# A change to a kernel

A Trainium2 kernel in Tile for eight cores. Each change is traced through the code before it is run; then its result is given, and at the end why.

## The inputs

From the reference program:

~~~python
kernel_name = 'mk_seq_postln_d1_jaxref_r8_83b021'
~~~

The reference program's inputs, by name, type and shape, before any split over the cores:

~~~text
L0_attn_embeddings: bfloat16 [8, 512, 128]
L0_attn_W_Q: bfloat16 [128, 128]
L0_attn_W_K: bfloat16 [128, 128]
L0_attn_W_V: bfloat16 [128, 128]
L0_ffn_gate_w: bfloat16 [128, 8]
L0_ffn_gate_b: bfloat16 [8]
L0_ffn_w1: bfloat16 [8, 128, 512]
L0_ffn_b1: bfloat16 [8, 512]
L0_ffn_w2: bfloat16 [8, 512, 128]
L0_ffn_b2: bfloat16 [8, 128]
L0_ffn_ln_g: bfloat16 [128]
L0_ffn_ln_b: bfloat16 [128]
~~~

## The kernel

This version passes the check below.

~~~python
import concourse.bass as bass
import concourse.tile as tile
from concourse import mybir
from concourse.libnrt import (
    PhysicalAddress,
    get_dma_mask_from_physical,
    logical_to_physical_core_id,
)
F32 = mybir.dt.float32
BF16 = mybir.dt.bfloat16
ALU = mybir.AluOpType
ACT = mybir.ActivationFunctionType
AX = mybir.AxisListType
ET = mybir.EngineType
NEG = -1.0e30
EPS = 1e-5
TEMP = 0.9
def input_shard_spec():
    return {"L0_attn_embeddings": (("core_a", "core_b", "hbm"), None, None)}
def _bcast(ap, parts):
    a = ap.unsqueeze(0)
    return a.broadcast_to([parts, *a.shape[1:]])
def kernel(tc, ins, outs):
    nc = tc.nc
    V, S, T, G = nc.vector, nc.scalar, nc.tensor, nc.gpsimd
    emb = ins["L0_attn_embeddings"]
    out = outs[0]
    scale = 1.0 / float(128.0) ** 0.5
    with (
        tc.sbuf_pool(name="const", bufs=1) as cp,
        tc.sbuf_pool(name="work", bufs=4) as wk,
        tc.sbuf_pool(name="hid", bufs=3) as hp,
        tc.psum_pool(name="ps", bufs=1) as ps,
    ):
        uid = [0]
        def bank(n):
            uid[0] += 1
            return ps.tile([128, 512], F32, name=f"b{uid[0]}", offset=2048 * n)
        def bankh(n):
            uid[0] += 1
            return ps.tile([128, 1024], BF16, name=f"b{uid[0]}", offset=2048 * n)
        def big(n):
            uid[0] += 1
            return ps.tile([128, 2, 512], F32, name=f"b{uid[0]}", offset=4096 * n)
        x_sb = cp.tile([128, 4, 128], BF16, name="x_sb")
        wq = cp.tile([128, 128], BF16, name="wq")
        wk_ = cp.tile([128, 128], BF16, name="wk")
        wva = cp.tile([128, 144], BF16, name="wva")
        gw = cp.tile([128, 8], BF16, name="gw")
        gb = cp.tile([1, 8], BF16, name="gb")
        w1 = cp.tile([128, 8, 512], BF16, name="w1")
        w1p = cp.tile([128, 8, 512], BF16, name="w1p")
        w2 = cp.tile([128, 8, 4, 128], BF16, name="w2")
        b2 = cp.tile([16, 2, 128], BF16, name="b2")
        lng = cp.tile([128, 128], BF16, name="lng")
        lnb = cp.tile([128, 128], BF16, name="lnb")
        w1d = ins["L0_ffn_w1"]
        w2d = ins["L0_ffn_w2"]
        def load_w1(es):
            nc.sync.dma_start(out=w1[:, es], in_=w1d[es].rearrange("e d f -> d e f"))
        def load_w2(es):
            nc.sync.dma_start(out=w2[:, es], in_=w2d[es].rearrange("e (p q) d -> p e q d", q=4))
        V.memset(b2[:], 0.0)
        nc.sync.dma_start(out=x_sb[:], in_=emb[0].rearrange("(c p) d -> p c d", p=128))
        nc.sync.dma_start(out=wq[:], in_=ins["L0_attn_W_Q"][:, :])
        nc.sync.dma_start(out=wk_[:], in_=ins["L0_attn_W_K"][:, :])
        nc.sync.dma_start(out=wva[:, 0:128], in_=ins["L0_attn_W_V"][:, :])
        nc.sync.dma_start(out=gw[:], in_=ins["L0_ffn_gate_w"][:, :])
        load_w1(slice(0, 2))
        nc.sync.dma_start(out=gb[:], in_=ins["L0_ffn_gate_b"][:].unsqueeze(0))
        load_w1(slice(2, 4))
        nc.sync.dma_start(out=w1p[127:128].rearrange("o e f -> o (e f)"),
                          in_=ins["L0_ffn_b1"][:, :].rearrange("e f -> (e f)").unsqueeze(0))
        load_w2(slice(0, 2))
        load_w1(slice(4, 8))
        load_w2(slice(2, 4))
        load_w2(slice(4, 8))
        for k in range(2):
            nc.sync.dma_start(out=b2[8 * k:8 * k + 8, k], in_=ins["L0_ffn_b2"][:, :])
        nc.sync.dma_start(out=lnb[:], in_=_bcast(ins["L0_ffn_ln_b"][:], 128))
        nc.sync.dma_start(out=lng[:], in_=_bcast(ins["L0_ffn_ln_g"][:], 128))
        gath = [cp.tile([128, 7, 128], BF16, name=f"gath{c}") for c in range(4)]
        groups = [list(range(8))]
        with (
            tc.collective(replica_groups=groups, shared_outs=[g[:] for g in gath], sems=4) as cc,
            tc.manual_schedule(engines={ET.PE, ET.Activation, ET.DVE, ET.Pool}),
        ):
            recv = cc.sems
            negones = cp.tile([128, 128], BF16, name="negones")
            V.memset(negones[:], -1.0)
            ident = cp.tile([128, 128], BF16, name="ident")
            V.memset(ident[:], 0.0)
            dummy = cp.tile([128, 1], F32, name="dummy")
            V.memset(dummy[:], 0.0)
            S.activation(dummy[:], dummy[:], ACT.Exp)
            G.affine_select(out=ident[:], in_=ident[:], compare_op=ALU.not_equal, fill=1.0,
                            base=0, pattern=[[-1, 128]], channel_multiplier=1)
            wide = negones[:].unsqueeze(1).broadcast_to([128, 2, 128])
            wt = bank(7)
            def warm(k):
                for _ in range(k):
                    T.matmul(wt[:, 0:256].rearrange("p (a b) -> p a b", b=128), negones[:], wide)
            warm(10)
            maskq = cp.tile([128, 128], BF16, name="maskq")
            V.memset(maskq[:], 0.0)
            G.affine_select(out=maskq[:], in_=maskq[:], compare_op=ALU.is_ge, fill=NEG,
                            base=0, pattern=[[-1, 128]], channel_multiplier=1)
            maskk = cp.tile([128, 128], BF16, name="maskk")
            V.memset(maskk[:], 0.0)
            G.affine_select(out=maskk[:], in_=maskk[:], compare_op=ALU.is_ge, fill=NEG,
                            base=0, pattern=[[1, 128]], channel_multiplier=-1)
            a0 = cp.tile([128, 128], BF16, name="a0")
            G.affine_select(out=a0[:], in_=ident[:], compare_op=ALU.not_equal, fill=-1.0,
                            base=-127, pattern=[[0, 128]], channel_multiplier=1)
            ones = cp.tile([128, 128], BF16, name="ones")
            V.memset(ones[:], 1.0)
            mhalf = cp.tile([128, 1], F32, name="mhalf")
            V.memset(mhalf[:], -0.5)
            va = cp.tile([128, 4, 137], BF16, name="va")
            V.memset(va[:, :, 136:137], 1.0)
            x1b = cp.tile([128, 4, 128], BF16, name="x1b")
            V.memset(x1b[:, :, 127:128], 1.0)
            tieb = cp.tile([128, 8], F32, name="tieb")
            for e in range(8):
                V.memset(tieb[:, e:e + 1], -1e-6 * e)
            xt = cp.tile([128, 512], BF16, name="xt")
            qt = cp.tile([128, 512], BF16, name="qt")
            kt = cp.tile([128, 512], BF16, name="kt")
            for a in range(2):
                xt_ps = bankh(a)
                hs = slice(a * 256, a * 256 + 256)
                for b in range(2):
                    T.transpose(xt_ps[:, b * 128:(b + 1) * 128], x_sb[:, 2 * a + b, :], ident[:])
                (V.tensor_copy if a == 0 else S.copy)(xt[:, hs], xt_ps[:, 0:256])
            warm(2)
            for a in range(2):
                hs = slice(a * 256, a * 256 + 256)
                q_ps = bank(2 + 2 * a)
                T.matmul(q_ps[:, 0:256], wq[:], xt[:, hs])
                S.copy(qt[:, hs], q_ps[:, 0:256])
                k_ps = bank(3 + 2 * a)
                T.matmul(k_ps[:, 0:256], wk_[:], xt[:, hs])
                V.tensor_copy(kt[:, hs], k_ps[:, 0:256])
            xe = cp.tile([128, 4, 136], F32, name="xe")
            G.tensor_copy(xe[:, :, 0:128], x_sb[:])
            sp = [None] * 4
            m = [wk.tile([128, 1], F32, name="m") for _ in range(4)]
            dg = [wk.tile([128, 128], BF16, name="dg") for _ in range(4)]
            pt = [wk.tile([128, 512], BF16, name="pt") for _ in range(4)]
            def qi(i):
                return qt[:, i * 128:(i + 1) * 128]
            def s_mm(i):
                n = (i + 1) * 128
                T.matmul(sp[i][0], qi(i), kt[:, 0:n], start=True, stop=False)
                T.matmul(sp[i][0][:, n - 128:n], ident[:], maskq[:], start=False, stop=True)
            def s_max(i):
                V.reduce_max(m[i][:], sp[i][0], axis=AX.X)
                V.tensor_scalar(dg[i][:], ident[:], m[i][:], None, ALU.mult)
            def st_mm(i):
                st = sp[i][1]
                for j in range(i + 1):
                    sj = st[:, j * 128:(j + 1) * 128]
                    T.matmul(sj, kt[:, j * 128:(j + 1) * 128], qi(i), start=True, stop=False)
                    if j == i:
                        T.matmul(sj, ident[:], maskk[:], start=False, stop=False)
                    T.matmul(sj, negones[:], dg[i][:], start=False, stop=True)
            def exps(i):
                S.activation(pt[i][:, 0:(i + 1) * 128], sp[i][1], ACT.Exp, scale=scale)
            def prep(e, wp):
                T.matmul(wp, a0[:], w1[:, e, :])
            def prep_out(e, wp):
                S.copy(w1p[0:127, e, :], wp[0:127])
            def s_bank(n, i):
                return bank(n)[:, 0:(i + 1) * 128]
            def prep1(e, n):
                wp = bank(n)
                prep(e, wp[:])
                prep_out(e, wp[:])
            wvt_ps = bankh(6)
            T.transpose(wvt_ps[:, 0:128], wva[:, 0:128], ident[:])
            wvt = cp.tile([128, 128], BF16, name="wvt")
            S.copy(wvt[:], wvt_ps[:, 0:128])
            G.tensor_copy(wva[:, 136:144], gw[:])
            sp[0] = (s_bank(0, 0), s_bank(4, 0))
            sp[1] = (s_bank(1, 1), s_bank(5, 1))
            s_mm(0)
            s_max(0)
            s_mm(1)
            s_max(1)
            sm_ps = bank(6)
            T.matmul(sm_ps[:, 0:8], wvt[:], gw[:])
            T.matmul(sm_ps[:, 8:16], ones[:], gw[:])
            T.matmul(sm_ps[:, 16:24], ones[0:1, :], gb[:])
            S.copy(wva[:, 128:136], sm_ps[:, 0:8])
            csgb = cp.tile([128, 16], F32, name="csgb")
            S.copy(csgb[:], sm_ps[:, 8:24])
            G.tensor_tensor(csgb[:, 8:16], csgb[:, 8:16], tieb[:], ALU.add)
            sp[2] = (s_bank(2, 2), s_bank(0, 2))
            s_mm(2)
            s_max(2)
            st_mm(0)
            exps(0)
            sp[3] = (s_bank(3, 3), s_bank(1, 3))
            s_mm(3)
            def vproj(a):
                v_ps = bank(6 + a)
                for b in range(2):
                    c = 2 * a + b
                    T.matmul(v_ps[:, b * 144:b * 144 + 144], xt[:, c * 128:(c + 1) * 128], wva[:])
                v3 = v_ps[:, 0:288].rearrange("p (b n) -> p b n", b=2)
                S.copy(va[:, 2 * a:2 * a + 2, 0:136], v3[:, :, 0:136])
                S.copy(xe[:, 2 * a:2 * a + 2, 128:136], v3[:, :, 136:144])
            vproj(0)
            st_mm(1)
            exps(1)
            y = cp.tile([128, 4, 136], F32, name="y")
            mv = cp.tile([128, 4, 2], F32, name="mv")
            rstd = cp.tile([128, 4], F32, name="rstd")
            x1T = cp.tile([128, 4, 128], BF16, name="x1T")
            logit = cp.tile([128, 4, 8], F32, name="logit")
            m8 = cp.tile([128, 4, 8], F32, name="m8")
            p = cp.tile([128, 4, 8], F32, name="p")
            acc = cp.tile([128, 4, 128], F32, name="acc")
            xb = cp.tile([128, 4, 128], F32, name="xb")
            op = [None] * 4
            def pv(i, n):
                op[i] = bank(n)
                for j in range(i + 1):
                    T.matmul(op[i][:, 0:137], pt[i][:, j * 128:(j + 1) * 128], va[:, j, :],
                             start=(j == 0), stop=(j == i))
            def ln1(i):
                V.scalar_tensor_tensor(y[:, i, :], xe[:, i, :], op[i][:, 136:137], op[i][:, 0:136],
                                       ALU.mult, ALU.add)
                er2 = wk.tile([128, 1], F32, name="er2")
                S.activation(er2[:], op[i][:, 136:137], ACT.Square, scale=EPS ** 0.5)
                yield
                bs = wk.tile([128, 6], F32, name="bs")
                V.bn_stats(bs[:], y[:, i, 0:128])
                yield
                V.bn_aggr(mv[:, i, :], bs[:])
                yield
                ve = wk.tile([128, 1], F32, name="ve")
                V.tensor_scalar(ve[:], mv[:, i, 1:2], er2[:], None, ALU.add)
                G.tensor_tensor(rstd[:, i:i + 1], ve[:], mhalf[:], ALU.pow)
                yield
                V.tensor_scalar(x1b[:, i, 0:127], y[:, i, 0:127], mv[:, i, 0:1], rstd[:, i:i + 1],
                                ALU.subtract, ALU.mult)
                yield
            def x1t_mm(i, n, copy):
                tp = bankh(n)
                T.transpose(tp[:, 0:128], x1b[:, i, :], ident[:])
                copy(x1T[:, i, :], tp[:, 0:128])
            def gate(a, n0, n1):
                t2 = slice(2 * a, 2 * a + 2)
                sh = [128, 2, 8]
                cs = csgb[:, 0:8].unsqueeze(1).broadcast_to(sh)
                gbb = csgb[:, 8:16].unsqueeze(1).broadcast_to(sh)
                lg = logit[:, t2, :]
                V.tensor_tensor(lg, cs, mv[:, t2, 0:1].broadcast_to(sh), ALU.mult)
                yield
                V.tensor_tensor(lg, y[:, t2, 128:136], lg, ALU.subtract)
                yield
                V.tensor_tensor(lg, lg, rstd[:, t2].unsqueeze(2).broadcast_to(sh), ALU.mult)
                yield
                V.tensor_tensor(lg, lg, gbb, ALU.add)
                yield
                for i in (2 * a, 2 * a + 1):
                    V.max(m8[:, i, :], logit[:, i, :])
                yield
                nb = wk.tile([128, 2], F32, name="nb")
                V.tensor_tensor(nb[:], m8[:, t2, 0], m8[:, t2, 1], ALU.add)
                kp = wk.tile(sh, F32, name="kp")
                V.tensor_tensor(kp[:], lg, m8[:, t2, 1:2].broadcast_to(sh), ALU.is_ge)
                yield
                z = wk.tile(sh, F32, name="z")
                V.scalar_tensor_tensor(z[:], lg, 2.0, nb[:].unsqueeze(2).broadcast_to(sh), ALU.mult, ALU.subtract)
                th = wk.tile(sh, F32, name="th")
                S.activation(th[:], z[:], ACT.Tanh, scale=0.5 / TEMP)
                G.tensor_scalar(th[:], th[:], 0.5, 0.5, ALU.mult, ALU.add)
                yield
                V.tensor_tensor(p[:, t2, :], kp[:], th[:], ALU.mult)
                pb = wk.tile([128, 16], BF16, name="pb")
                G.tensor_copy(pb[:].rearrange("p (a e) -> p a e", a=2), p[:, t2, :])
                yield
                tp = bankh(n0)
                T.transpose(tp[0:16, 0:128], pb[:], ident[:])
                pT = wk.tile([16, 128], BF16, name="pT")
                S.copy(pT[:], tp[0:16, 0:128])
                yield
                bp = bank(n1)
                T.matmul(bp[:, 0:256], pT[:], b2[:].rearrange("k a d -> k (a d)"))
                S.copy(acc[:, t2, :], bp[:, 0:256].rearrange("p (a d) -> p a d", a=2))
                yield
            def resid(i):
                G.tensor_scalar(xb[:, i, :], y[:, i, 0:128], mv[:, i, 0:1], rstd[:, i:i + 1], ALU.subtract, ALU.mult)
                G.tensor_tensor(xb[:, i, :], xb[:, i, :], lnb[:], ALU.add)
            w1q = w1p[:].rearrange("d e (p q) -> d e q p", q=4)
            hps, hsb = {}, {}
            def ffn1(i, a, n):
                h_ps = big(n)
                for b in range(2):
                    for f in range(4):
                        T.matmul(h_ps[:, b, f * 128:(f + 1) * 128], w1q[:, 2 * a + b, f, :], x1T[:, i, :])
                h = hp.tile([128, 2, 512], BF16, name="h")
                S.activation(h[:], h_ps[:], ACT.Gelu)
                hsb[i, a] = h
            def ffn2(i, a, n):
                h = hsb[i, a]
                y_ps = bank(n)
                for b in range(2):
                    e = 2 * a + b
                    for f in range(4):
                        T.matmul(y_ps[:, b * 128:(b + 1) * 128], h[:, b, f * 128:(f + 1) * 128], w2[:, e, f, :],
                                 start=(f == 0), stop=(f == 3))
                for b in range(2):
                    e = 2 * a + b
                    V.scalar_tensor_tensor(acc[:, i, :], y_ps[:, b * 128:(b + 1) * 128], p[:, i, e:e + 1],
                                           acc[:, i, :], ALU.mult, ALU.add)
            def stats(src):
                bs = wk.tile([128, 6], F32, name="bs")
                V.bn_stats(bs[:], src)
                yield
                mv2 = wk.tile([128, 2], F32, name="mv2")
                V.bn_aggr(mv2[:], bs[:])
                yield
                ve = wk.tile([128, 1], F32, name="ve")
                V.tensor_scalar(ve[:], mv2[:, 1:2], EPS, None, ALU.add)
                rs2 = wk.tile([128, 1], F32, name="rs2")
                G.tensor_tensor(rs2[:], ve[:], mhalf[:], ALU.pow)
                return mv2, rs2
            def finish(i):
                t = wk.tile([128, 128], F32, name="t")
                mv2, rs2 = yield from stats(acc[:, i, :])
                V.scalar_tensor_tensor(t[:], acc[:, i, :], mv2[:, 0:1], lng[:], ALU.subtract, ALU.mult)
                yield
                V.scalar_tensor_tensor(t[:], t[:], rs2[:], xb[:, i, :], ALU.mult, ALU.add)
                yield
                mv3, rs3 = yield from stats(t[:])
                yield
                res = wk.tile([128, 128], BF16, name="res")
                V.tensor_scalar(res[:], t[:], mv3[:, 0:1], rs3[:], ALU.subtract, ALU.mult)
                ts = slice(i * 128, (i + 1) * 128)
                for arm in tc.SwitchCoreId([ET.Pool, ET.SP], n=256):
                    rank = arm.logical % 8
                    base = arm.logical - rank
                    if rank:
                        dst = logical_to_physical_core_id(base, arm.node_id_4)
                        pa = PhysicalAddress.from_phys(dst, node_id=arm.node_id_4)
                        cc.remote_dma(
                            gath[i][:, rank - 1], res[:], remote_sem=recv[i], pid=pa.pnc, routing_id=pa.rid,
                            dma_engine_mask=get_dma_mask_from_physical(arm.pa.phys, dst),
                        )
                    else:
                        cc.wait_entry_barrier(synchronizes=[gath[i][:]])
                        nc.sync.dma_start(out=out[0, ts], in_=res[:])
                        inc = sum(
                            get_dma_mask_from_physical(
                                logical_to_physical_core_id(base + k, arm.node_id_4), arm.pa.phys
                            ).bit_count()
                            for k in range(1, 8)
                        )
                        cc.wait_inc(recv[i], inc, acquire=[gath[i][:]])
                        nc.sync.dma_start(out=out[1:8, ts].rearrange("r p d -> p r d"), in_=gath[i][:])
                yield
            def run(*gens):
                live = list(gens)
                while live:
                    for g in list(live):
                        if next(g, g) is g:
                            live.remove(g)
            def some(queue, k):
                while queue and k:
                    if next(queue[0], queue) is queue:
                        queue.pop(0)
                    else:
                        k -= 1
            L = [ln1(i) for i in range(4)]
            def go(g, k=1):
                for _ in range(k):
                    next(g, None)
            vproj(1)
            prep1(0, 4)
            pv(0, 6)
            go(L[0])
            st_mm(2)
            exps(2)
            prep1(1, 5)
            s_max(3)
            go(L[0])
            pv(1, 7)
            go(L[0])
            st_mm(3)
            exps(3)
            S.activation(dummy[:], dummy[:], ACT.Gelu)
            go(L[1])
            go(L[0])
            go(L[1], 3)
            pv(2, 4)
            go(L[2])
            prep1(2, 2)
            prep1(3, 3)
            go(L[0])
            x1t_mm(0, 5, V.tensor_copy)
            pv(3, 6)
            go(L[1])
            x1t_mm(1, 7, V.tensor_copy)
            go(L[3])
            ffn1(0, 0, 0)
            g0, g1 = gate(0, 6, 7), gate(1, 6, 7)
            go(g0, 2)
            go(L[2])
            go(g0)
            go(L[2])
            go(g0)
            go(L[3])
            go(g0)
            go(L[2])
            go(g0)
            go(L[3])
            go(g0)
            go(L[3])
            w45 = big(1)
            for e in range(4, 6):
                prep(e, w45[:, e - 4])
                prep_out(e, w45[:, e - 4])
            ffn1(0, 1, 2)
            go(g0, 3)
            w67 = big(0)
            for e in range(6, 8):
                prep(e, w67[:, e - 6])
                prep_out(e, w67[:, e - 6])
            ffn1(0, 2, 1)
            ffn2(0, 0, 6)
            go(L[2])
            x1t_mm(2, 7, S.copy)
            go(L[3])
            ffn1(0, 3, 2)
            ffn2(0, 1, 6)
            x1t_mm(3, 7, S.copy)
            for i in range(4):
                resid(i)
            steps = [(i, a) for i in range(4) for a in range(4)]
            queue = [g1]
            for n in range(2, 16):
                if n < 14:
                    ffn1(*steps[n + 2], (n + 1) % 3)
                ffn2(*steps[n], 6 + n % 2)
                some(queue, 3)
                if steps[n][1] == 3:
                    queue.append(finish(steps[n][0]))
            some(queue, 99)
~~~

## The check

Each version is built for the chip and then run in the instruction-level simulator with its race detector on. The run must end, and the outputs must be finite and agree with the reference within bounds. A version can fail by a data race, a semaphore race, a deadlock, NaN or inf, wrong values, a read of memory that it has not written, or a refusal by the build. The simulator fills memory that was never written with NaN and refuses most reads of bytes that still belong to an earlier tile. Tile gives a tile its slot at its first write; tiles of one tag take their slots in the order in which the code first writes them, while other ready work may be reordered; a deadlock over slots is found when the kernel is built. The race detector takes semaphore waits and drains, with what follows from them, as order. Queue order serves between TensorE's matmuls and transposes, except in the row-tile case below; on another engine it does not order a compute instruction's write after an earlier compute instruction's read, whatever the distance. It also counts as data races, when nothing orders them, two engines on one PSUM bank and 32-partition quadrant, reads included; two matmuls from different row tiles of one tiling mode into one bank and quadrant; and two Pool instructions in which different Q7 cores both read or both write the same 16 partitions, the cores being counted from each operand's start partition. A wait on an engine's compute instruction covers its earlier compute instructions. Most reads of SBUF or PSUM bytes last written under another tensor's name are refused, padding included.

## Change 1, to the kernel above

~~~diff
--- before.py
+++ after.py
@@ -64,9 +64,9 @@
         nc.sync.dma_start(out=x_sb[:], in_=emb[0].rearrange("(c p) d -> p c d", p=128))
         nc.sync.dma_start(out=wq[:], in_=ins["L0_attn_W_Q"][:, :])
         nc.sync.dma_start(out=wk_[:], in_=ins["L0_attn_W_K"][:, :])
+        load_w1(slice(0, 2))
         nc.sync.dma_start(out=wva[:, 0:128], in_=ins["L0_attn_W_V"][:, :])
         nc.sync.dma_start(out=gw[:], in_=ins["L0_ffn_gate_w"][:, :])
-        load_w1(slice(0, 2))
         nc.sync.dma_start(out=gb[:], in_=ins["L0_ffn_gate_b"][:].unsqueeze(0))
         load_w1(slice(2, 4))
         nc.sync.dma_start(out=w1p[127:128].rearrange("o e f -> o (e f)"),
@@ -170,6 +170,7 @@
                 T.matmul(wp, a0[:], w1[:, e, :])
             def prep_out(e, wp):
                 S.copy(w1p[0:127, e, :], wp[0:127])
+            w1q = w1p[:].rearrange("d e (p q) -> d e q p", q=4)
             def s_bank(n, i):
                 return bank(n)[:, 0:(i + 1) * 128]
             def prep1(e, n):
@@ -187,6 +188,7 @@
             s_max(0)
             s_mm(1)
             s_max(1)
+            prep1(0, 3)
             sm_ps = bank(6)
             T.matmul(sm_ps[:, 0:8], wvt[:], gw[:])
             T.matmul(sm_ps[:, 8:16], ones[:], gw[:])
@@ -232,7 +234,7 @@
                 V.scalar_tensor_tensor(y[:, i, :], xe[:, i, :], op[i][:, 136:137], op[i][:, 0:136],
                                        ALU.mult, ALU.add)
                 er2 = wk.tile([128, 1], F32, name="er2")
-                S.activation(er2[:], op[i][:, 136:137], ACT.Square, scale=EPS ** 0.5)
+                V.tensor_scalar(er2[:], op[i][:, 136:137], EPS, op[i][:, 136:137], ALU.mult, ALU.mult)
                 yield
                 bs = wk.tile([128, 6], F32, name="bs")
                 V.bn_stats(bs[:], y[:, i, 0:128])
@@ -378,37 +380,40 @@
             def go(g, k=1):
                 for _ in range(k):
                     next(g, None)
+            w3 = bank(3)
+            def prepa(e, n):
+                wp = bank(n)
+                prep(e, wp[:])
+                return wp[:]
             vproj(1)
-            prep1(0, 4)
             pv(0, 6)
-            go(L[0])
             st_mm(2)
+            prep1(1, 5)
             exps(2)
-            prep1(1, 5)
             s_max(3)
-            go(L[0])
+            prep1(2, 4)
             pv(1, 7)
-            go(L[0])
             st_mm(3)
             exps(3)
             S.activation(dummy[:], dummy[:], ACT.Gelu)
+            go(L[0], 2)
             go(L[1])
+            go(L[0], 2)
+            go(L[1])
+            pv(2, 5)
+            prep(3, w3[:])
+            go(L[1], 2)
+            go(L[2])
             go(L[0])
-            go(L[1], 3)
-            pv(2, 4)
-            go(L[2])
-            prep1(2, 2)
-            prep1(3, 3)
-            go(L[0])
-            x1t_mm(0, 5, V.tensor_copy)
-            pv(3, 6)
+            x1t_mm(0, 6, V.tensor_copy)
+            pv(3, 4)
+            ffn1(0, 0, 0)
+            prep_out(3, w3[:])
             go(L[1])
             x1t_mm(1, 7, V.tensor_copy)
             go(L[3])
-            ffn1(0, 0, 0)
-            g0, g1 = gate(0, 6, 7), gate(1, 6, 7)
-            go(g0, 2)
-            go(L[2])
+            ffn1(1, 0, 1)
+            g0, g1 = gate(0, 4, 4), gate(1, 4, 5)
             go(g0)
             go(L[2])
             go(g0)
@@ -417,35 +422,51 @@
             go(L[2])
             go(g0)
             go(L[3])
+            go(g0, 2)
+            go(L[2])
+            go(L[3])
             go(g0)
+            w4 = prepa(4, 5)
+            ffn2(0, 0, 6)
+            ffn1(0, 1, 0)
+            prep_out(4, w4)
+            go(g0, 3)
+            ffn1(1, 1, 1)
+            w5 = prepa(5, 5)
+            ffn2(1, 0, 7)
+            prep_out(5, w5)
+            ffn1(0, 2, 0)
+            go(L[2])
             go(L[3])
-            w45 = big(1)
-            for e in range(4, 6):
-                prep(e, w45[:, e - 4])
-                prep_out(e, w45[:, e - 4])
-            ffn1(0, 1, 2)
-            go(g0, 3)
-            w67 = big(0)
-            for e in range(6, 8):
-                prep(e, w67[:, e - 6])
-                prep_out(e, w67[:, e - 6])
-            ffn1(0, 2, 1)
-            ffn2(0, 0, 6)
-            go(L[2])
-            x1t_mm(2, 7, S.copy)
-            go(L[3])
-            ffn1(0, 3, 2)
             ffn2(0, 1, 6)
-            x1t_mm(3, 7, S.copy)
+            w6 = prepa(6, 4)
+            prep_out(6, w6)
+            ffn1(1, 2, 1)
+            x1t_mm(2, 5, S.copy)
+            w7 = prepa(7, 5)
+            prep_out(7, w7)
+            ffn2(1, 1, 7)
+            x1t_mm(3, 4, S.copy)
+            ffn1(0, 3, 0)
+            ffn2(0, 2, 6)
+            ffn1(1, 3, 1)
+            ffn2(1, 2, 7)
             for i in range(4):
                 resid(i)
+            ffn1(2, 0, 2)
+            ffn2(0, 3, 6)
+            queue = [g1, finish(0)]
+            some(queue, 4)
+            ffn1(2, 1, 0)
+            ffn2(1, 3, 7)
+            queue.append(finish(1))
+            some(queue, 4)
             steps = [(i, a) for i in range(4) for a in range(4)]
-            queue = [g1]
-            for n in range(2, 16):
+            for n in range(8, 16):
                 if n < 14:
-                    ffn1(*steps[n + 2], (n + 1) % 3)
+                    ffn1(*steps[n + 2], (n + 3) % 3)
                 ffn2(*steps[n], 6 + n % 2)
-                some(queue, 3)
+                some(queue, 4)
                 if steps[n][1] == 3:
                     queue.append(finish(steps[n][0]))
             some(queue, 99)
~~~

### Trace

1. The hunks in order.
 - The `load_w1(slice(0, 2))` DMA moves ahead of the `wva` and `gw` DMAs.
 - `w1q` is also defined early, as a view of `w1p`.
 - `prep1(0, 3)` moves up to just after `s_max(1)`, on PSUM bank 3.
 - `er2` moves from ScalarE to a VectorE `tensor_scalar` that reads `op[i][:, 136:137]` twice.
 - `w3 = bank(3)` and `prepa` are new. The `pv`, `prep`, `x1t_mm` and `ffn1` calls are reordered over banks 3 to 7 and the pairs `big(0)` and `big(1)`.
 - `gate` moves to banks 4/4 and 4/5, and the `go` steps are regrouped.
 - The `w45` and `w67` blocks become single `prepa` calls, and `ffn2` calls are interleaved with them.
 - The final loop starts at 8 with `some(queue, 4)`, after two explicit `some(queue, 4)` calls.

2. DMA order. `load_w1(slice(0, 2))` fills `w1[:, 0:2]`, and `prep` reads it through `T.matmul(wp, a0[:], w1[:, e, :])`. Both use the same tile name, so Tile places the wait. This is harmless.

3. The early `w1q`. `w1p[:].rearrange(...)` only builds an access pattern. The first real read is in `ffn1(0, 0, 0)`, which uses experts 0 and 1. Rows 0:127 come from `prep1(0, 3)` and `prep1(1, 5)`, both issued earlier. Row 127 comes from the `b1` DMA into `w1p[127:128]`. Every byte has a writer ahead of it.

4. `prep1(0, 3)`. Bank 3 last held `k_ps` for a=0, whose reader `V.tensor_copy(kt[:, hs], ...)` is issued earlier. `a0` is made well before. The next user, `sp[3][0]`, is first written in `s_mm(3)`, after `prep_out(0)` is issued on ScalarE. No cycle arises.

5. `er2`. The tensor input is one PSUM column, and the same column serves as pointer scalar. The Trainium skill's PSUM page allows one PSUM tensor input and does not count pointer scalars. The value is EPS·s·s, equal to the square of s·EPS^0.5. The output is fp32 in SBUF.

6. Banks up to `ffn1(1, 0, 1)`.
 - `prep1(1, 5)` follows `exps(1)`, and `prep1(2, 4)` follows `exps(0)`.
 - `pv(2, 5)` follows `prep_out(1)`, and `pv(3, 4)` follows `prep_out(2)`.
 - `w3` is first written by `prep(3, w3[:])`, after `s_max(3)` has read bank 3.
 - `x1t_mm(0, 6, ...)` needs `op[0]` finished. Its readers are both in step 1 of `L[0]`, already issued.
 - `big(0)` covers banks 0 and 1, last read by `exps(2)` and `exps(3)`.
 - `big(1)` covers banks 2 and 3. `s_max(2)` and `prep_out(3, w3[:])` both precede it.

 Each earlier reader is issued before the new writer, so no slot wait runs backwards.

7. Slots of `h`, three of them. The order of writes is (0,0), (1,0), (0,1), (1,1), (0,2), (1,2), (0,3), (1,3), (2,0), (2,1). The fourth needs `ffn2(0, 0, 6)` done, and that call stands before `ffn1(1, 1, 1)`. The fifth needs `ffn2(1, 0, 7)`, which also stands before it. The ninth needs `ffn2(1, 2, 7)`, which is earlier as well. No deadlock comes from this tag.

8. The generator counts for `g0`. Does `ffn2(0, 0, 6)` have its operands? `gate` yields ten times:
 - 1 to 4: the `lg` arithmetic
 - 5: `V.max`
 - 6: `nb` and `kp`
 - 7: `z` and `th`
 - 8: `p` and `pb`
 - 9: `tp` and `pT`
 - 10: `bp` and `acc`

 The gap between the last two hunks is old lines 415 and 416, which the full listing gives as `go(L[3])` and `go(g0)`. After the change the calls on `g0` are therefore 1, 1, 1 (hidden), 1, then `go(g0, 2)`, then `go(g0)`. That is seven advances. Next come `w4 = prepa(4, 5)` and `ffn2(0, 0, 6)`. Only after `ffn1(0, 1, 0)` and `prep_out(4, w4)` does `go(g0, 3)` run steps 8 to 10.

9. Following that `ffn2`. It issues `V.scalar_tensor_tensor(acc[:, i, :], y_ps[...], p[:, i, e:e + 1], acc[:, i, :], ALU.mult, ALU.add)` with i=0 and e=0, 1. The only writer of `p[:, 0:2, :]` is step 8, `V.tensor_tensor(p[:, t2, :], kp[:], th[:], ALU.mult)`. The first writer of `acc[:, 0:2, :]` should be step 10, `S.copy(acc[:, t2, :], ...)`. Neither has been issued.
 Could reordering save it? `tc.manual_schedule` names DVE, and Tile's dependencies come from the access history in trace order. A read traced before the write cannot be made to follow it. Both `p` and `acc` are fresh tiles in a bufs=1 pool, with no earlier write anywhere. The read therefore meets memory never written, on every schedule.

10. Consequence for values. Even if the read went through, step 10's `S.copy` later overwrites `acc[:, 0, :]`, so the contribution of experts 0 and 1 to tile 0 would be lost. That comes second to the read.

11. `g1` in the tail. The queue begins `[g1, finish(0)]`, and two `some(queue, 4)` calls advance `g1` by eight, up to `p` and `pb`. The loop's first trip, n=8, issues `ffn1(2, 2, 2)` and then `ffn2(2, 0, 6)` before its own `some`. So `acc[:, 2, :]` is read before step 10 of `g1` writes it. The same fault recurs, this time on `acc` alone.

12. Remaining places. Steps of `L[2]` and `L[3]` reach five before `x1t_mm(2, 5, ...)` and `x1t_mm(3, 4, ...)`. `prep_out` for experts 2 and 3 precedes `ffn1(0, 1, 0)`, for 4 and 5 precedes `ffn1(0, 2, 0)`, and for 6 and 7 precedes `ffn1(0, 3, 0)`. In `gate(0, 4, 4)`, `pT` is copied out of bank 4 before `bp` is written there. `resid` and `finish(0)` come after their inputs.

13. Weighing. The bank and slot changes hold. The certain and earliest fault is `ffn2(0, 0, 6)` standing before `go(g0, 3)`: VectorE reads `p` and `acc` for tile 0 with no earlier write of either. The `acc[:, 2, :]` read at n=8 repeats the fault later. The expected outcome is a refusal for reading unwritten memory. NaN in the results or wrong values would be only its later shape.

Verdict before the run: it reads memory that it has not written, or goes out of bounds (chance of passing: 3 in 100).

### Result

The version read memory that it had not written, or went out of bounds.

~~~text
concourse.bass_interp.WorkerFailure: Worker process crashed during simulation: 1 (exit code 1), 2 (exit code 1), 3 (exit code 1), 4 (exit code 1), 5 (exit code 1), 6 (exit code 1), 7 (exit code 1), 8 (exit code 1)
Worker 1 raised RuntimeError: Attempt to read data for sbuf tensor acc_296 (id: 58) accessed memory that's uninitialized
(The other workers' errors are in this exception's `raised`, and on stderr.)
~~~

## Trying a fix

Step 9 found this fault: the tensor `acc_296` in worker 1's message is its `acc`, read by `ffn2(0, 0, 6)` ahead of `go(g0, 3)`. Step 11 names the same slip with `g1`. Each gate has to finish before the first `ffn2` that uses its rows.

~~~diff
--- before.py
+++ after.py
@@ -428,8 +428,8 @@
             go(g0)
             w4 = prepa(4, 5)
-            ffn2(0, 0, 6)
             ffn1(0, 1, 0)
             prep_out(4, w4)
             go(g0, 3)
+            ffn2(0, 0, 6)
             ffn1(1, 1, 1)
             w5 = prepa(5, 5)
@@ -461,5 +461,5 @@
             ffn2(1, 3, 7)
             queue.append(finish(1))
-            some(queue, 4)
+            some(queue, 6)
             steps = [(i, a) for i in range(4) for a in range(4)]
             for n in range(8, 16):
~~~

`g0` now makes all ten steps before `ffn2(0, 0, 6)`, and `g1` makes four plus six before `ffn2(2, 0, 6)`. The moved call still precedes `ffn1(1, 1, 1)`, whose fourth `h` tile needs the first slot back, so no deadlock should arise. Steps 9 and 10 of `g1` take banks 4 and 5 after the Gelu of `ffn1(2, 0, 2)` and before `ffn1(2, 2, 2)`. What remains is a fault hidden behind the first. Chance of passing: 88 in 100.

The patched version passed the check.

The run confirms that with both edits the version passes in the simulator; it was not run on a chip. It tested the two edits together, so neither alone is proven. The patch cures the fault: gate values and accumulators now precede their use. Given up is the placing of the `ffn2(0, 0, 6)` matmuls ahead of the last three steps of `g0`. The printed code shows no other place to mend.

## Why change 1 failed

The rule is that every tile operand that a VectorE instruction reads, an accumulator included, has been written by an earlier instruction. It comes from the check, which refuses most reads of memory not yet written.

In the passing kernel `go(g0, 3)` stood before `ffn2(0, 0, 6)`, and `g1` ended its ten steps in the trips n=2 to n=5, before `ffn2(2, 0, 6)` at n=8.

A chip would be harmed (not run): by the code, the later `S.copy` overwrites `acc[:, 0, :]`, so the share of experts 0 and 1 for tile 0 is lost.

The trace in hindsight. Step 9 decided it, resting on the count of seven advances in step 8, which recounts correctly; the two lines hidden between hunks were taken from the full listing.

The first result settles a refused read of `acc`. It does not show whether `p` would be refused too, nor the second fault of step 11. That fault recounts correctly: in the failing version `g1` has eight advances when `acc[:, 2, :]` is read at n=8. It was not run alone. The patched version gives `g1` ten advances before the loop, four and then six.

To carry over. When a change reorders calls that advance a generator, count its advances up to each consumer, and check that the steps that write what the consumer reads, here the gate values `p` and the first value of `acc`, come before it. An accumulator's initial overwrite must also come before the first addition into it, or that addition is lost.
